# A change to a kernel

A Trainium2 kernel in raw Bass for eight cores. Each change is traced through the code before it is run; then its result is given, and at the end why.

## The inputs

From the reference program:

~~~python
kernel_name = 'mk_sandwich_d1_jaxref_1024_826f98'
def setup_inputs(seed: int = 0):
    np.random.seed(seed)
    _w = jnp.asarray
    def _L0_attn_setup():
        import math
        import jax, jax.numpy as jnp
        import numpy as np
        N_HEAD = 16
        STEP_DIM = 4
        def _make_mask(T):
            m = jnp.tril(jnp.ones((T, T), dtype=jnp.float32))
            cols = jnp.arange(T)
            keep_col = cols % STEP_DIM != STEP_DIM - 1
            return m * keep_col[None, :].astype(jnp.float32)
        key = jax.random.key(seed)
        ks = jax.random.split(key, 9)
        B, T, C = (2, 2048, 1024)
        s = 1.0 / math.sqrt(C)
        return {'x': jax.random.normal(ks[0], (B, T, C), dtype=jnp.float32), 'Wq': jax.random.normal(ks[1], (C, C), dtype=jnp.float32) * s, 'bq': jnp.zeros((C,), dtype=jnp.float32), 'Wk': jax.random.normal(ks[2], (C, C), dtype=jnp.float32) * s, 'bk': jnp.zeros((C,), dtype=jnp.float32), 'Wv': jax.random.normal(ks[3], (C, C), dtype=jnp.float32) * s, 'bv': jnp.zeros((C,), dtype=jnp.float32), 'Wp': jax.random.normal(ks[4], (C, C), dtype=jnp.float32) * s, 'bp': jnp.zeros((C,), dtype=jnp.float32)}
    _L0_attn_in = _L0_attn_setup()
    def _L0_ffn_setup():
        import jax, jax.numpy as jnp
        import numpy as np
        NUM_OPS, B, T, D = (8, 8, 512, 1024)
        key = jax.random.key(seed)
        k1, k2, k3, k4 = jax.random.split(key, 4)
        x = jax.random.normal(k1, (B, T, D), dtype=jnp.float32)
        W = jax.random.normal(k2, (NUM_OPS, D, D), dtype=jnp.float32) * 0.02
        b = jnp.zeros((NUM_OPS, D), dtype=jnp.float32)
        logits = 0.001 * jax.random.normal(k3, (NUM_OPS,), dtype=jnp.float32)
        u = jax.random.uniform(k4, (NUM_OPS,), dtype=jnp.float32, minval=1e-06, maxval=1.0 - 1e-06)
        return {'x': x, 'W': W, 'b': b, 'logits': logits, 'u': u}
    _L0_ffn_in = _L0_ffn_setup()
    _d = {
        "L0_attn_x": _L0_attn_in["x"],
        "L0_attn_Wq": _L0_attn_in["Wq"],
        "L0_attn_bq": _L0_attn_in["bq"],
        "L0_attn_Wk": _L0_attn_in["Wk"],
        "L0_attn_bk": _L0_attn_in["bk"],
        "L0_attn_Wv": _L0_attn_in["Wv"],
        "L0_attn_bv": _L0_attn_in["bv"],
        "L0_attn_Wp": _L0_attn_in["Wp"],
        "L0_attn_bp": _L0_attn_in["bp"],
        "L0_ffn_W": _L0_ffn_in["W"],
        "L0_ffn_b": _L0_ffn_in["b"],
        "L0_ffn_logits": _L0_ffn_in["logits"],
        "L0_ffn_u": _L0_ffn_in["u"],
    }
    _x0 = _d["L0_attn_x"]
    _d["L0_attn_x"] = jax.random.normal(jax.random.fold_in(jax.random.key(seed), 1), (4, 4096, 1024), dtype=_x0.dtype)
    del _x0
    return _d
~~~

## The kernel

This version passes the check below. Parts that the changes do not touch are left out, as marked.

~~~python
import numpy as np
import ml_dtypes
import concourse.bass as bass
import concourse.mybir as mybir
from concourse.bass_utils import run_bass_kernel_spmd
from concourse.bass_core_rust import IndirectOffsetOnAxis
F32 = mybir.dt.float32
BF16 = mybir.dt.bfloat16
I32 = mybir.dt.int32
AF = mybir.ActivationFunctionType
ALU = mybir.AluOpType
AX = mybir.AxisListType
B, T, C, H, D = 4, 4096, 1024, 16, 64
KT = 3072
TQ = 2048
NT = 4
# ... lines 17 to 26 left out
        key = 128 * j + np.arange(128)
# ... lines 28 to 42 left out
FIRST, LAST = [], []
for _t in range(NT):
    for _hp in range(8):
        FIRST.append(len(STEPS) // 2)
        STEPS += [(8 * _t + _hp, parts) for parts in steps_of(_t)]
        LAST.append(len(STEPS) // 2 - 1)
# ... lines 49 to 54 stand in the diff
def unit_us(u):
    return {"K": 1.32, "Q": 1.73, "V": 1.73, "N": 0.4, "C": 0.2, "O": 1.73, "F": 1.73}[u[0]]
def proj_units(n):
    q = [("Q", n, e) for e in range(8)]
    k0, k1 = [[("K", g, e) for e in range(8)] for g in (2 * n, 2 * n + 1)]
    v0, v1 = [[("V", g, sc, eh) for sc in range(3) for eh in range(2)] for g in (2 * n, 2 * n + 1)]
# ... lines 61 to 64 left out
def lead_units():
# ... lines 66 to 68 left out
    v = [("V", g, sc, eh) for g in (0, 1) for sc in range(3) for eh in range(2)]
# ... lines 70 to 74 left out
def post_units():
    o = [[("O", s, eh) for eh in range(2)] for s in range(16)]
    f = [[("F", s, eh) for eh in range(2)] for s in range(16)]
    mid = o[0] + o[1]
# ... lines 79 to 86 stand in the diff
    for u in units:
        n = 8 if u[0] in "KQVOF" else 1
        for c in range(n):
            here = out.setdefault(first + int(count * done / total), [])
            if here and here[-1][0] == u:
                here[-1] = (u, here[-1][1], c + 1)
            else:
                here.append((u, c, c + 1))
            done += unit_us(u) / n
    return out
def whole(u):
    return (u, 0, 8 if u[0] in "KQVOF" else 1)
def step_us(s):
    return sum(w for _, _, w, _ in STEPS[s][1]) / 512
def clock(fills):
    begin, end, now = [], {}, 0.0
    for m in range(NP):
        begin.append(now)
        wide = step_us(2 * m) + step_us(2 * m + 1)
        pe = 0.2 + 0.22 * wide
        for u, c0, c1 in fills.get(m, []):
            pe += unit_us(u) * (c1 - c0) / whole(u)[2]
            end[u] = now + pe
        pe += 0.1 + 0.44 * wide
        now += max(pe, 0.2 + 1.07 * wide)
    begin.append(now)
    return begin, end
# ... lines 114 to 122 left out
TILES = token_tiles()
Q_TILE = [6, 10, 20, 30]
KV_TILE = [0, 3, 14, 17, 24, 27, 34, 37]
def make_order():
    ln = {i: 5.0 + 2.7 * i for i in range(10)}
    lead, end, now = lead_units(), {}, 0.0
    for u in lead:
# ... lines 130 to 132 left out
        end[u] = now
    lead_us = now + 1.0
    ln = {i: x - lead_us for i, x in ln.items()}
    end = {u: x - lead_us for u, x in end.items()}
# ... lines 137 to 147 stand in the diff
    for t in (0, 1):
        q_free, kv_free = end["Q", t + 1, 7], end["V", 2 * t + 2, 2, 1]
        ln.update({Q_TILE[t + 2] + i: max(q_free - 4.0, ln[Q_TILE[t + 2] - 1] + 4.0) + 4.2 * i for i in range(4)})
        ln.update({KV_TILE[2 * t + 4] + i: max(kv_free - 4.0, ln[KV_TILE[2 * t + 4] - 1] + 4.0) + 4.2 * i for i in range(3)})
        ln.update({KV_TILE[2 * t + 5] + i: start[t + 1] - 2.0 + 5.0 * i for i in range(3)})
    pe, dve, act, pool, sp = [], [], [], [], []
    for i, u in enumerate(lead):
        if u[0] == "T":
            pe.append((-200.0 + i, "turnin", u[1]))
        else:
            pe.append((-200.0 + i, "unit", whole(u)))
    for m in range(NP):
        pe.append((m, "qk", m))
# ... lines 161 to 168 stand in the diff
            act.append((x + 0.1, "feature", u[1]))
        elif u[0] in "KQ":
            by_act = (u[1] // 2 if u[0] == "K" else u[1]) < 3
            (act if by_act else dve).append((x + 0.1, "evict", u))
        elif u[0] == "V":
            dve.append((x + 0.1, "evict", u))
        elif u[0] == "N":
            e4 = end[u[1], u[2], 4 * u[3] + 3]
# ... lines 177 to 179 left out
            if u[1:] in (("K", 3, 1), ("K", 5, 1), ("K", 7, 1), ("Q", 0, 1)):
                dve.append((x + 0.6, "bound", u[2] // 2))
        elif u[0] == "C":
            dve.append((x + 0.1, "cmax", u[1]))
# ... lines 184 to 212 stand in the diff
        x = ln[i]
        dve.append((x, "stats", i))
        if i < 10:
            act.append((x + 2.0, "rstd", i))
            dve.append((x + 3.3, "apply", i))
        else:
            act.append((x + 2.4, "rstd", i))
            dve.append((x + 4.3, "apply", i))
            sp.append((x + 5.3, "feature", i))
            if i + 3 < 40:
                sp.append((x + 5.4, "token", i + 3))
    sp.append((-400.0, "consts", 0))
    for i in range(10):
        sp.append((-399.0 + i, "token", i))
    sp.append((-393.5, "consts", 1))
    for i in range(3):
        sp.append((-250.0 + i, "token", 10 + i))
# ... lines 230 to 234 left out
    for m in range(NP):
        for a in range(2):
            x = begin[m] + 0.4 + 1.1 * a
            act.append((x, "exp", 2 * m + a))
            if masked(2 * m + a):
                pool.append((x + 1.1, "mask", 2 * m + a))
# ... lines 241 to 251 stand in the diff
    pool.append((end["V", 7, 2, 1] + 0.5, "bf", 0))
    sp.append((end["V", 7, 2, 1] + 0.5, "biases", 0))
    return [sorted(q, key=lambda item: item[0]) for q in (pe, dve, act, pool, sp)]
PE_Q, DVE_Q, ACT_Q, POOL_Q, SP_Q = make_order()
def numbers(queue, *kinds):
    out = {}
    for _, kind, key in queue:
        if kind in kinds:
            out[key] = len(out) + 1
    return out
UNITS = [part[0] for _, kind, part in PE_Q if kind == "unit" and part[1] == 0]
UNIT_N = {u: i + 1 for i, u in enumerate(UNITS)}
EVD_N = numbers(DVE_Q, "evict")
EVA_N = numbers(ACT_Q, "evict")
SQ_N = numbers(DVE_Q, "square")
SQUARES = list(SQ_N)
NORM_N = numbers(DVE_Q, "norm")
# ... lines 269 to 274 stand in the diff
    xkv_d = nc.dram_tensor("xkv", [KT, C], F32, kind="ExternalInput").ap()
    wq_d = nc.dram_tensor("wq", [C, C], F32, kind="ExternalInput").ap()
    wk_d = nc.dram_tensor("wk", [C, C], F32, kind="ExternalInput").ap()
# ... lines 278 to 287 left out
    out_d = nc.dram_tensor("out", [TQ, C], F32, kind="ExternalOutput").ap()
    zscr_d = nc.dram_tensor("zscr", [32, C], F32, kind="Internal").ap()
# ... lines 290 to 310 left out
    def over(name, shape, dt, home, skip=0):
        return nc.alloc_sbuf_tensor_at(name, shape, dt, offset=place[home] + skip)
    Ksb = sb("Ksb", [128, 8, 8, 384], BF16)
    Vsb = sb("Vsb", [128, 24, 1040], BF16)
    QY = sb("QY", [128, NT, 8, 512], BF16)
    wkb = sb("wkb", [128, 8, C], BF16)
    wqb = sb("wqb", [128, 8, C], BF16)
    wvb = sb("wvb", [128, 8, C], BF16)
# ... lines 319 to 321 left out
    yev = [sb(f"yev{i}", [65, C], F32) for i in range(2)]
    zb = sb("zb", [64, C], F32)
# ... lines 324 to 331 left out
    cst = sb("cst", [128, 2], F32)
# ... lines 333 to 343 left out
    zr = sb("zr", [128, 2, 8], F32)
    zi = sb("zi", [128, 2, 8], F32)
# ... lines 346 to 350 left out
    xs_in = [over(f"xin{i}", [128, C], F32, "Vsb", 18 * 2080 + 4096 * i) for i in range(3)]
    fmQ = over("fmQ", [128, 8, 512], BF16, "Ksb", 6 * 6144)
    xs_lead = xs_in + [over(f"xq{i}", [128, C], F32, "QY", 8192 + 4096 * i) for i in range(6)] + [over("xz", [128, C], F32, "zb")]
    tok = [over(f"tok{i}", [128, C], BF16, "Ksb", 6 * 6144 + 8192 + 2048 * i) for i in range(2)]
    wpb = over("wpb", [128, 8, C], BF16, "wqb")
    wfb = over("wfb", [128, 8, C], BF16, "wkb")
    bpb = over("bpb", [128, C], F32, "wvb")
    bfb = over("bfb", [128, C], F32, "wvb", 4096)
    zf = over("zf", [128, C], F32, "wvb", 8192)
    ff = over("ff", [128, C], F32, "wvb", 12288)
# ... lines 361 to 370 stand in the diff
    s_tok = [sem(f"s_tok{i}") for i in range(3)]
    s_turnin = sem("s_turnin")
    s_feat = sem("s_feat")
# ... lines 374 to 380 left out
    s_bf = sem("s_bf")
    s_bp = sem("s_bp")
# ... lines 383 to 392 left out
    s_unit = sem("s_unit")
# ... lines 394 to 403 left out
    s_exp = sem("s_exp")
    s_mask = sem("s_mask")
    s_pv = sem("s_pv")
    s_ycopy = sem("s_ycopy")
    s_zrow = [sem(f"s_zrow{i}") for i in range(2)]
    s_zinv = sem("s_zinv")
    s_zout = sem("s_zout")
    s_zback = sem("s_zback")
    s_ynorm = sem("s_ynorm")
    s_res = [sem(f"s_res{i}") for i in range(4)]
# ... lines 414 to 418 left out
    s_x1 = sem("s_x1")
# ... lines 420 to 423 left out
    s_ln3 = sem("s_ln3")
    s_turn = [sem(f"s_turn{i}") for i in range(2)]
    s_fadd = sem("s_fadd")
    s_fbn = sem("s_fbn")
    s_fstat = sem("s_fstat")
    s_flog = sem("s_flog")
# ... lines 430 to 435 stand in the diff
            return (s_eva, EVA_N[u]) if u in EVA_N else (s_evd, EVD_N[u])
        if u[0] == "N":
            return s_norm, NORM_N[u]
        if u[0] == "C":
            return s_cmax, u[1] + 1
        return (s_zadd, ZADD_N[u[1:]]) if u[0] == "O" else (s_fadd, FADD_N[u[1:]])
# ... lines 442 to 446 left out
    def turn_bank(i):
        return sps[i % 2][:, (i // 2) % 2, :].bitcast(BF16).rearrange("p (c f) -> p c f", c=8)
    def tensor_engine():
        PE = nc.tensor
        def wait_tiles(first, count):
            if first < 10:
                PE.wait_ge(s_feat, first + count)
            else:
                for i in (first + count - 2, first + count - 1):
                    PE.wait_ge(s_fm[i % 2], 16 * (i // 2 - 4))
        def turnin(i):
            PE.wait_ge(s_apply, i + 1)
            if i >= 4:
                PE.wait_ge(s_feat, i - 3)
            for c in range(8):
                mm = PE.transpose(turn_bank(i)[:, c, :], tok[i % 2][:, 128 * c:128 * c + 128], cbf[:, 160:288])
            mm.then_inc(s_turnin, 1)
        def unit(part):
# ... lines 465 to 467 left out
            if n > 2 and c0 == 0:
                free_sem, free_n = evicted(UNITS[n - 3])
                PE.wait_ge(free_sem, free_n)
            if u[0] == "K":
# ... lines 472 to 476 left out
                for c in range(c0, c1):
                    mm = PE.matmul(ps[:, 0:384], wkb[:, c, 128 * e:128 * e + 128], fm[g % 2][:, c, :],
                                   start=(c == 0), stop=(c == 7))
            elif u[0] == "Q":
# ... lines 481 to 483 left out
                for c in range(c0, c1):
                    if t == 0 and e == 0 and c % 4 == 0:
                        PE.wait_ge(s_w["wq", c // 4], 16)
                    mm = PE.matmul(ps[:], wqb[:, c, 128 * e:128 * e + 128], fmQ[:, c, :],
                                   start=(c == 0), stop=(c == 7))
            elif u[0] == "V":
                _, g, sc, eh = u
                for c in range(c0, c1):
                    if (g, sc, eh) == (0, 0, 0) and c % 4 == 0:
                        PE.wait_ge(s_w["wv", c // 4], 16)
                    mm = PE.matmul(ps[:], fm[g % 2][:, c, 128 * sc:128 * sc + 128],
                                   wvb[:, c, 512 * eh:512 * eh + 512], start=(c == 0), stop=(c == 7))
            elif u[0] == "N":
                w = 384 if u[1] == "K" else 512
                PE.wait_ge(s_sq, SQ_N[u])
                for j in range(4):
                    mm = PE.matmul(ps[32 * j:32 * j + 32, 0:w], cbf[:, 0:32], ksq[:, w * j:w * j + w],
                                   start=True, stop=True, tile_position=(0, 32 * j))
            elif u[0] == "C":
                PE.wait_ge(s_bnd, 4 * (u[1] + 1))
                mm = PE.matmul(ps[:, 0:8], cbf[:, 32:160], prodm[:], start=True, stop=True)
            elif u[0] == "O":
                _, s, eh = u
# ... lines 507 to 509 left out
                for c in range(c0, c1):
                    if s == 0 and eh == 0 and c % 4 == 0:
                        PE.wait_ge(s_w["wp", c // 4], 16)
                    mm = PE.matmul(ps[:], QY[:, t, c, 128 * j:128 * j + 128],
                                   wpb[:, c, 512 * eh:512 * eh + 512], start=(c == 0), stop=(c == 7))
            else:
                _, s, eh = u
                if eh == 0 and c0 == 0:
                    PE.wait_ge(s_turn[s % 2], 16 * (s // 2 + 1))
                for c in range(c0, c1):
                    if s == 0 and eh == 0:
                        PE.wait_ge(s_wf[c], 16)
                    mm = PE.matmul(ps[:], ln3T[s % 2][:, c, :],
# ... lines 523 to 525 left out
        def qk(m):
            for s in (2 * m, 2 * m + 1):
# ... lines 528 to 531 left out
                if s >= 2:
                    PE.wait_ge(s_exp, s - 1)
                for c, n0, w, off in parts:
# ... lines 535 to 537 left out
                    mm = PE.matmul(sps[s % 2][:, 1, off:off + w], Ksb[64:128, g, hp, kc:kc + 128],
                                   QY[64:128, t, hp, n0:n0 + w], start=True, stop=True, tile_position=(64, 0))
                mm.then_inc(s_qk, 1)
        def qk_ready(t):
            for u in (("K", 2 * t, 7), ("K", 2 * t + 1, 7), ("Q", t, 7)):
                ev_sem, ev_n = evicted(u)
                PE.wait_ge(ev_sem, ev_n)
        def pv(m):
            k, _ = STEPS[2 * m]
            t, hp = k // 8, k % 8
            if m == FIRST[k]:
                if hp == 0:
                    PE.wait_ge(s_evd, EVD_N["V", 2 * t + 1, 2, 1])
                if t == 3 and hp == 0:
                    PE.wait_ge(s_fixed, 4)
                if k > 0:
                    PE.wait_ge(s_ycopy, k)
            for s in (2 * m, 2 * m + 1):
                if masked(s):
                    PE.wait_ge(s_mask, MASK_N[s])
                else:
                    PE.wait_ge(s_exp, s + 1)
                _, parts = STEPS[s]
                for c, n0, w, off in parts:
                    first = s == 2 * FIRST[k]
                    final = s == 2 * LAST[k] + 1 and off + w == 428
                    for hd in range(2):
                        h = 2 * hp + hd
                        mm = PE.matmul(yab[0:65, 512 * hd + n0:512 * hd + n0 + w],
# ... lines 567 to 572 stand in the diff
                unit(key)
            elif kind == "turnin":
# ... lines 575 to 582 stand in the diff
            x, st = x_of(i), lnst[:, i % 2, :]
            if i < 10:
                V.wait_ge(s_lead[i], 16)
            else:
                V.wait_ge(s_tok[i % 3], 16 * ((i - 10) // 3 + 1))
            V.bn_stats(out=st[:, 0:6], in_=x[:, 0:512]).then_inc(s_bn, 1)
            V.bn_stats(out=st[:, 6:12], in_=x[:, 512:1024]).then_inc(s_bn, 1)
            V.wait_ge(s_bn, 2 * i + 2)
            V.bn_aggr(out=st[:, 12:14], in_=st[:, 0:12]).then_inc(s_stat, 1)
        def apply(i):
            st = lnst[:, i % 2, :]
# ... lines 594 to 598 left out
            V.tensor_scalar(out=tok[i % 2][:], in0=x_of(i)[:], scalar1=st[:, 12:13], scalar2=st[:, 15:16],
                            op0=ALU.subtract, op1=ALU.mult).then_inc(s_apply, 1)
        def evict(u):
            ps = pj[UNIT_N[u] % 2]
            V.wait_ge(s_unit, UNIT_N[u])
            if u[0] == "V":
                _, g, sc, eh = u
                if u == ("V", 0, 0, 0):
                    V.wait_ge(s_bv, 16)
                dst = Vsb[:, 3 * g + sc, :].rearrange("p (h c) -> p h c", c=65)[:, 8 * eh:8 * eh + 8, 0:64]
                V.tensor_tensor(out=dst, in0=ps[:].rearrange("p (h c) -> p h c", c=64),
                                in1=bvb[:, 512 * eh:512 * eh + 512].rearrange("p (h c) -> p h c", c=64),
                                op=ALU.add).then_inc(s_evd, 1)
            elif u[0] == "K":
                _, g, e = u
                V.tensor_scalar(out=Ksb[:, g, e, :], in0=ps[:, 0:384], scalar1=bkc[:, e:e + 1], scalar2=None,
                                op0=ALU.add).then_inc(s_evd, 1)
# ... lines 616 to 619 left out
        def square(u):
            _, what, n, half = u
            ev_sem, ev_n = evicted((what, n, 4 * half + 3))
# ... lines 623 to 631 left out
        def norm(u):
            _, what, n, half = u
# ... lines 634 to 650 left out
            V.tensor_scalar(out=cc[:], in0=pj[UNIT_N["C", n] % 2][:, 0:8], scalar1=1e-12, scalar2=None,
                            op0=ALU.max).then_inc(s_cmax, 1)
# ... lines 653 to 691 left out
        def zadd(key):
            s, eh = key
# ... lines 694 to 702 left out
        def zstat(s):
            st = zst[:, s % 2, :]
# ... lines 705 to 709 left out
        def x1(s):
            st, xt = zst[:, s % 2, :], xst[:, s % 2, :]
# ... lines 712 to 717 left out
            for eh in range(2):
                V.bn_stats(out=xt[:, 6 * eh:6 * eh + 6], in_=xr[s % 4][:, 512 * eh:512 * eh + 512]).then_inc(s_xbn, 1)
            V.wait_ge(s_xbn, 2 * s + 2)
            V.bn_aggr(out=xt[:, 12:14], in_=xt[:, 0:12]).then_inc(s_xstat, 1)
        def layer3(s):
            xt = xst[:, s % 2, :]
            V.wait_ge(s_xroot, s + 1)
            if s > 0:
                V.wait_ge(s_turn[(s - 1) % 2], 16 * ((s - 1) // 2 + 1))
            V.tensor_scalar(out=ln3[:], in0=xr[s % 4][:], scalar1=xt[:, 12:13], scalar2=xt[:, 15:16],
                            op0=ALU.subtract, op1=ALU.mult).then_inc(s_ln3, 1)
        def fadd(key):
            s, eh = key
            u = ("F", s, eh)
            if u == ("F", 0, 0):
                V.wait_ge(s_bf, 16)
            V.wait_ge(s_unit, UNIT_N[u])
            if s > 0:
                V.wait_ge(s_fin, 2 * s - 1)
            V.tensor_tensor(out=ff[:, 512 * eh:512 * eh + 512], in0=pj[UNIT_N[u] % 2][:],
                            in1=bfb[:, 512 * eh:512 * eh + 512], op=ALU.add).then_inc(s_fadd, 1)
        def fstat(s):
            st = fst[:, s % 2, :]
            for eh in range(2):
                V.wait_ge(s_fadd, FADD_N[s, eh])
                V.bn_stats(out=st[:, 6 * eh:6 * eh + 6], in_=ff[:, 512 * eh:512 * eh + 512]).then_inc(s_fbn, 1)
            V.wait_ge(s_fbn, 2 * s + 2)
            V.bn_aggr(out=st[:, 12:14], in_=st[:, 0:12]).then_inc(s_fstat, 1)
        def final(s):
            st, x = fst[:, s % 2, :], xr[s % 4]
            V.wait_ge(s_froot, s + 1)
            V.scalar_tensor_tensor(out=x[:], in0=ff[:], scalar=st[:, 15:16], in1=x[:],
                                   op0=ALU.mult, op1=ALU.add).then_inc(s_fin, 1)
            V.scalar_tensor_tensor(out=sml[:, s % 4, 1:2], in0=st[:, 12:13], scalar=st[:, 15:16],
                                   in1=sml[:, s % 4, 0:1], op0=ALU.mult, op1=ALU.add).then_inc(s_fin, 1)
# ... lines 753 to 758 stand in the diff
                V.memset(cst[:, 1:2], -LOG8).then_inc(s_fixed, 1)
                V.memset(Vsb[:, 0:18, :].rearrange("p t (h c) -> p (t h) c", c=65)[:, :, 64:65],
                         1.0).then_inc(s_fixed, 1)
# ... lines 762 to 794 left out
            elif kind == "x1":
                x1(key)
            elif kind == "ln3":
                layer3(key)
            elif kind == "fadd":
# ... lines 800 to 807 stand in the diff
            st = lnst[:, i % 2, :]
            A.wait_ge(s_stat, i + 1)
            A.activation(out=st[:, 14:15], in_=st[:, 13:14], func=AF.Ln, bias=cst[:, 0:1],
                         scale=1.0).then_inc(s_logv, 1)
            A.wait_ge(s_logv, i + 1)
            A.activation(out=st[:, 15:16], in_=st[:, 14:15], func=AF.Exp, scale=-0.5).then_inc(s_rstd, 1)
        def feature(i):
            A.wait_ge(s_turnin, i + 1)
            A.activation(out=fm_view(i), in_=turn_bank(i), func=AF.Copy).then_inc(s_feat, 1)
        def zroot(s):
            st = zst[:, s % 2, :]
            A.wait_ge(s_zstat, s + 1)
            A.activation(out=st[:, 14:15], in_=st[:, 13:14], func=AF.Ln, bias=cst[:, 0:1],
                         scale=1.0).then_inc(s_zlog, 1)
            A.wait_ge(s_zlog, s + 1)
            A.activation(out=st[:, 15:16], in_=st[:, 14:15], func=AF.Exp, scale=-0.5).then_inc(s_zroot, 1)
        def x1root(s):
            st = xst[:, s % 2, :]
            A.wait_ge(s_xstat, s + 1)
            A.activation(out=st[:, 14:15], in_=st[:, 13:14], func=AF.Ln, bias=cst[:, 0:1],
                         scale=1.0).then_inc(s_xlog, 1)
            A.wait_ge(s_xlog, s + 1)
            A.activation(out=st[:, 15:16], in_=st[:, 14:15], func=AF.Exp, scale=-0.5).then_inc(s_xroot, 1)
        def froot(s):
            st = fst[:, s % 2, :]
            A.wait_ge(s_fstat, s + 1)
            A.activation(out=st[:, 14:15], in_=st[:, 13:14], func=AF.Ln, bias=cst[:, 0:1],
                         scale=1.0).then_inc(s_flog, 1)
            A.wait_ge(s_flog, s + 1)
            A.activation(out=st[:, 15:16], in_=st[:, 14:15], func=AF.Exp, scale=-0.5).then_inc(s_froot, 1)
        def evict(u):
            ps = pj[UNIT_N[u] % 2]
            if u == ("K", 0, 0):
                A.wait_ge(s_const, 48)
            A.wait_ge(s_unit, UNIT_N[u])
            if u[0] == "K":
                _, g, e = u
                A.activation(out=Ksb[:, g, e, :], in_=ps[:, 0:384], func=AF.Identity,
                             bias=bkc[:, e:e + 1], scale=1.0).then_inc(s_eva, 1)
            else:
                _, t, e = u
                A.activation(out=QY[:, t, e, :], in_=ps[:], func=AF.Identity,
                             bias=bqc[:, e:e + 1], scale=1.0).then_inc(s_eva, 1)
        def croot(n):
            A.wait_ge(s_cmax, n + 1)
            A.activation(out=cc[:], in_=cc[:], func=AF.Ln).then_inc(s_clog, 1)
            A.wait_ge(s_clog, n + 1)
            A.activation(out=cc[:], in_=cc[:], func=AF.Exp, scale=0.5, bias=cst[:, 1:2]).then_inc(s_croot, 1)
        def exp(s):
            k, parts = STEPS[s]
            wide = sum(w for _, _, w, _ in parts)
            if s == 2 * FIRST[k] and k % 8 == 0:
                A.wait_ge(s_negc, k // 8 + 1)
            A.wait_ge(s_qk, s + 1)
            if s >= 4:
# ... lines 863 to 868 stand in the diff
                A.activation(out=gt[:, 0:1], in_=cst[:, 0:1], func=AF.Ln).then_inc(s_warm, 1)
            elif kind == "feature":
                feature(key)
            elif kind == "gumbel":
                A.wait_ge(s_lu, 16)
                A.wait_ge(s_warm, 1)
                A.activation(out=gt[:, 0:8], in_=lub[:, 8:16], func=AF.Ln).then_inc(s_gum, 1)
                A.wait_ge(s_gum, 1)
                A.activation(out=gt[:, 8:16], in_=gt[:, 0:8], func=AF.Ln, scale=-1.0).then_inc(s_gum, 1)
# ... lines 878 to 883 left out
            elif kind == "exp":
                exp(key)
            elif kind == "zroot":
# ... lines 887 to 894 stand in the diff
            G.dma_start(out=dst[:, :, 512 * h:512 * h + 512],
                        in_=src[:, 512 * h:512 * h + 512].rearrange("(c p) f -> p c f", p=128)
                        ).then_inc(s_w[name, h], 16)
        def mask(s):
            k, parts = STEPS[s]
            G.wait_ge(s_exp, s + 1)
            for i, (c, _, _, off) in enumerate(parts):
                j = c - 6 * (k // 8)
                view = Pr[:, s % 4, :, off:off + BAND]
                op = G.tensor_tensor(out=view, in0=view, in1=mk[:, j:j + 1, :].broadcast_to([128, 2, BAND]),
                                     op=ALU.mult)
            op.then_inc(s_mask, 1)
        def load_rows(name, dst, src, h):
# ... lines 908 to 913 stand in the diff
                load("wk", wkb, wk_d, 1)
                G.wait_ge(s_w["wk", 1], 16)
                load_rows("wq", wqb, wq_d, 0)
                load_rows("wq", wqb, wq_d, 1)
                G.wait_ge(s_w["wq", 0], 16)
                load_rows("wv", wvb, wv_d, 0)
                load_rows("wv", wvb, wv_d, 1)
                G.dma_start(out=mk[:].rearrange("p j f -> p (j f)"), in_=mk_d).then_inc(s_mk, 16)
# ... lines 922 to 927 stand in the diff
                load_rows("wp", wpb, wp_d, 1)
            elif kind == "wf":
                G.wait_ge(s_sel, 8)
                G.wait_ge(s_unit, UNIT_N["K", 7, 7])
                for c in range(8):
                    G.indirect_dma_start(out=wfb[:, c, :], out_offset=None, in_=wf_d,
                                         in_offset=IndirectOffsetOnAxis(gcol[:, c:c + 1], 0)
                                         ).then_inc(s_wf[c], 16)
            else:
                G.wait_ge(s_unit, UNIT_N["V", 7, 2, 1])
                G.indirect_dma_start(out=bfb[:], out_offset=None, in_=bf_d,
                                     in_offset=IndirectOffsetOnAxis(gidx[:, 0:1], 0)).then_inc(s_bf, 16)
    def sync_engine():
        S = nc.sync
        def token(i):
            what, row, _, _ = TILES[i]
            src = xkv_d if what == "kv" else xq_d
            if i < 10:
                if i == 3:
                    S.wait_ge(s_lead[0], 16)
                if i == 6:
                    S.wait_ge(s_w["wk", 1], 16)
                S.dma_start(out=x_of(i)[:], in_=src[row:row + 128, :]).then_inc(s_lead[i], 16)
            else:
                if i == 10:
                    S.wait_ge(s_w["wq", 1], 16)
                S.wait_ge(s_apply, i - 2 if i >= 13 else i % 3 + 1)
                S.dma_start(out=x_of(i)[:], in_=src[row:row + 128, :]).then_inc(s_tok[i % 3], 16)
        def feature(i):
            what, row, slot, _ = TILES[i]
            S.wait_ge(s_apply, i + 1)
            if what == "q" and row >= 512:
                S.wait_ge(s_unit, UNIT_N["Q", row // 512 - 1, 7])
            if what == "kv" and row >= 768:
                S.wait_ge(s_unit, UNIT_N["V", row // 384 - 2, 2, 1])
            S.dma_start(out=fm_view(i), in_=tok[i % 2][:], transpose=True).then_inc(s_fm[i % 2], 16)
        for _, kind, key in SP_Q:
            if kind == "token":
                token(key)
            elif kind == "consts" and key == 0:
                S.dma_start(out=cbf[:], in_=cbf_c).then_inc(s_cbf, 16)
            elif kind == "consts":
                S.dma_start(out=lub[:], in_=lu_d[0].partition_broadcast(128)).then_inc(s_lu, 16)
                S.dma_start(out=cfs[:], in_=cf_c).then_inc(s_const, 16)
                S.dma_start(out=bqc[:], in_=bq_d).then_inc(s_const, 16)
                S.dma_start(out=bkc[:], in_=bk_d).then_inc(s_const, 16)
                S.dma_start(out=bvb[:], in_=bv_d[0].partition_broadcast(128)).then_inc(s_bv, 16)
            elif kind == "feature":
                feature(key)
            elif kind == "zrow":
                S.wait_ge(s_ycopy, key + 1)
                S.dma_start(out=zr[:, key % 2, :], in_=yev[key % 2][64:65, :]).then_inc(s_zrow[key % 2], 16)
            elif kind == "zout":
                S.wait_ge(s_zinv, key + 1)
                S.dma_start(out=zscr_d[key].rearrange("(p f) -> p f", p=128),
                            in_=zi[:, key % 2, :]).then_inc(s_zout, 16)
            elif kind == "zback":
                S.wait_ge(s_zout, 16 * (key + 1))
                if key > 0:
                    S.wait_ge(s_ynorm, 2 * key)
                S.dma_start(out=zb[:], in_=zscr_d[key].partition_broadcast(64)).then_inc(s_zback, 16)
            elif kind == "biases":
                S.wait_ge(s_unit, UNIT_N["V", 7, 2, 1])
                S.dma_start(out=bpb[:], in_=bp_d[0].partition_broadcast(128)).then_inc(s_bp, 16)
            elif kind == "resid":
                if key == 0:
                    S.wait_ge(s_unit, UNIT_N["V", 7, 2, 1])
                if key >= 4:
# ... lines 996 to 1010 stand in the diff
    pool_engine()
    sync_engine()
    return nc
# ... lines 1014 to 1041 left out
    for core in range(8):
# ... lines 1043 to 1054 left out
    for core in range(8):
# ... lines 1056 to 1058 left out
~~~

## The check

Each version is built for the chip and then run in the instruction-level simulator with its race detector on. The run must end, and the outputs must be finite and agree with the reference within bounds. A version can fail by a data race, a semaphore race, a deadlock, NaN or inf, wrong values, a read of memory that it has not written, or a refusal by the build. The simulator fills memory that was never written with NaN and refuses most reads of bytes that still belong to an earlier tile.

## Change 1, to the kernel above

~~~diff
--- before.py
+++ after.py
@@ -49,6 +49,7 @@
 NP = len(STEPS) // 2
 BASE = [FIRST[8 * t] for t in range(NT)]
 COUNT = [LAST[8 * t + 7] + 1 - FIRST[8 * t] for t in range(NT)]
+TAIL = [12, 13, 14, 15]
 def masked(s):
     k, parts = STEPS[s]
     return parts[0][0] >= 6 * (k // 8)
@@ -79,8 +80,7 @@
     for s in range(2, 12):
         mid += o[s] + f[s - 2]
     mid += f[10] + f[11]
-    end = o[12] + o[13] + o[14] + f[12] + o[15] + f[13] + f[14] + f[15]
-    return mid, end
+    return mid
 def spread(units, first, count):
     total = sum(unit_us(u) for u in units)
     out, done = {}, 0.0
@@ -137,11 +137,9 @@
     fills = {}
     for t in range(3):
         fills.update(spread(proj_units(t + 1), BASE[t], COUNT[t] * 0.94))
-    mid, last = post_units()
-    fills.update(spread(mid, BASE[3] + 1, COUNT[3] * 0.98))
+    fills.update(spread(post_units(), BASE[3] + 1, COUNT[3] * 0.98))
     begin, fill_end = clock(fills)
     end.update(fill_end)
-    end.update({u: begin[NP] + 17.0 + 2 * i for i, u in enumerate(last)})
     start = [begin[BASE[t]] for t in range(NT)] + [begin[NP]]
     ln.update({10 + i: end["Q", 0, 7] - 2.0 + 4.0 * i for i in range(4)})
     ln.update({14 + i: end["V", 1, 1, 1] + 4.0 * i for i in range(6)})
@@ -161,8 +159,9 @@
         for i, u in enumerate(fills.get(m, [])):
             pe.append((m + 0.1 + 0.01 * i, "unit", u))
         pe.append((m + 1.5, "pv", m))
-    for i, u in enumerate(last):
-        pe.append((NP + 2.0 + i, "unit", whole(u)))
+    for i, s in enumerate(TAIL):
+        pe.append((NP + 2.0 + 0.1 * i, "tailo", s))
+        pe.append((NP + 3.0 + 0.1 * i, "tailf", s))
     squared = z_free = f_free = -200.0
     for u, x in end.items():
         if u[0] == "T":
@@ -184,29 +183,27 @@
             act.append((x + 0.6, "croot", u[1]))
             dve.append((x + 1.4, "negc", u[1]))
         elif u[0] == "O":
-            late = 1.0 if x < start[4] else 0.4
             x = max(x, z_free)
             dve.append((x + 0.2, "zadd", u[1:]))
             if u[2] == 1:
-                z_free = x + 1.2 + 5.6 * late
+                z_free = x + 1.2 + 5.6
                 dve.append((x + 1.2, "zstat", u[1]))
-                act.append((x + 1.2 + 4.0 * late, "zroot", u[1]))
-                dve.append((x + 1.2 + 5.5 * late, "x1", u[1]))
-                act.append((x + 1.2 + 10.0 * late, "x1root", u[1]))
-                dve.append((x + 1.2 + 11.5 * late, "ln3", u[1]))
-                sp.append((x + 1.2 + 12.5 * late, "turn", u[1]))
+                act.append((x + 1.2 + 4.0, "zroot", u[1]))
+                dve.append((x + 1.2 + 5.5, "x1", u[1]))
+                act.append((x + 1.2 + 10.0, "x1root", u[1]))
+                dve.append((x + 1.2 + 11.5, "ln3", u[1]))
+                sp.append((x + 1.2 + 12.5, "turn", u[1]))
         elif u[0] == "F":
-            late = 1.0 if x < start[4] else 0.4
             x = max(x, f_free)
             dve.append((x + 0.2, "fadd", u[1:]))
             if u[2] == 1:
-                f_free = x + 1.2 + 6.1 * late
+                f_free = x + 1.2 + 6.1
                 dve.append((x + 1.2, "fstat", u[1]))
-                act.append((x + 1.2 + 4.0 * late, "froot", u[1]))
-                dve.append((x + 1.2 + 6.0 * late, "final", u[1]))
-                sp.append((x + 1.2 + 9.0 * late, "store", u[1]))
+                act.append((x + 1.2 + 4.0, "froot", u[1]))
+                dve.append((x + 1.2 + 6.0, "final", u[1]))
+                sp.append((x + 1.2 + 9.0, "store", u[1]))
                 if u[1] + 4 < 16:
-                    sp.append((x + 1.2 + 12.0 * late, "resid", u[1] + 4))
+                    sp.append((x + 1.2 + 12.0, "resid", u[1] + 4))
     for s in range(4):
         sp.append((start[3] - 1.0 + 0.01 * s, "resid", s))
     for i in range(40):
@@ -241,11 +238,27 @@
     for k in range(32):
         x = begin[LAST[k] + 2] if LAST[k] + 2 <= NP else begin[NP] + 1.0
         dve.append((x, "ycopy", k))
-        sp.append((x + 1.4, "zrow", k))
+        by = sp if k < 31 else act
+        by.append((x + 1.4, "zrow", k))
         dve.append((x + 4.2, "zinv", k))
-        sp.append((x + 4.6, "zout", k))
-        sp.append((x + 7.6, "zback", k))
+        by.append((x + 4.6, "zout", k))
+        by.append((x + 7.6, "zback", k))
         dve.append((x + 13.5, "ynorm", k))
+    at = begin[NP] + 16.0
+    z_at, x_at, f_at, last_at = [0.0, 1.4, 5.2, 9.0], [2.8, 6.6, 10.4, 12.8], [15.2, 18.6, 22.0, 26.0], [17.4, 21.0, 24.5, 28.3]
+    for j, s in enumerate(TAIL):
+        dve.append((at + z_at[j], "tailz", s))
+        act.append((at + z_at[j] + 1.4, "tailzroot", s))
+        dve.append((at + x_at[j], "tailx", s))
+        act.append((at + x_at[j] + 2.4, "tailln", s))
+        sp.append((at + x_at[j] + 4.5, "turn", s))
+        dve.append((at + f_at[j], "tailfs", s))
+        act.append((at + f_at[j] + 1.4, "tailfroot", s))
+        dve.append((at + last_at[j], "taillast", s))
+        act.append((at + last_at[j] + 0.6, "tailout", s))
+        sp.append((at + last_at[j] + 1.2, "tailstore", s))
+    for i in range(3):
+        pool.append((begin[FIRST[30]] + 1.0 + 9.0 * i, "biasrow", i))
     pool.append((-400.0, "weights", 0))
     pool.append((end["Q", 3, 7] + 0.5, "wp", 0))
     pool.append((end["K", 7, 7] + 0.5, "wf", 0))
@@ -269,6 +282,7 @@
 MASK_N = numbers(POOL_Q, "mask")
 ZADD_N = numbers(DVE_Q, "zadd")
 FADD_N = numbers(DVE_Q, "fadd")
+BROWS = 16
 def build_nc():
     nc = bass.Bass("TRN2", target_bir_lowering=False, dynamic_dma_scratch_size=2048)
     xq_d = nc.dram_tensor("xq", [TQ, C], F32, kind="ExternalInput").ap()
@@ -361,10 +375,17 @@
     xr = [over(f"xr{i}", [128, C], F32, "fmA", 4096 * i) for i in range(3)] + [over("xr3", [128, C], F32, "ksq")]
     ln3 = over("ln3", [128, C], BF16, "bvb")
     ln3T = [over("ln3Ta", [128, 8, 128], BF16, "bvb", 2048), ln3Tb]
+    brow = [over(f"brow{i}", [128, C], BF16, "QY", 2048 * i) for i in range(2)]
+    bsel = over("bsel", [128, 128], BF16, "QY", 4096)
+    tst = over("tst", [128, 4, 64], F32, "QY", 4608)
+    brest = [over(f"brest{i}", [128, C], F32, "QY", 8192 + 4096 * i) for i in range(2)]
+    ln3t = [ln3, over("ln3t", [128, C], BF16, "wvb", 8192)]
     fm = [fmA, fmB, fmQ]
     sps = [nc.alloc_psum_tensor(f"sps{i}", [128, 2, 512], F32) for i in range(2)]
     yab = nc.alloc_psum_tensor("yab", [128, 1024], F32)
-    pj = [nc.alloc_psum_tensor(f"pj{i}", [128, 512], F32) for i in range(2)]
+    pjs = nc.alloc_psum_tensor("pj", [128, 2, 512], F32)
+    pj = [pjs[:, i, :] for i in range(2)]
+    tail_ps = [pjs[:], sps[0][:], sps[1][:], yab[:].rearrange("p (a f) -> p a f", a=2)]
     def sem(name):
         return nc.alloc_semaphore(name=name)
     s_lead = [sem(f"s_lead{i}") for i in range(10)]
@@ -430,6 +451,25 @@
     s_froot = sem("s_froot")
     s_fin = sem("s_fin")
     s_done = sem("s_done")
+    s_brow = sem("s_brow")
+    s_ot = sem("s_ot")
+    s_ft = sem("s_ft")
+    s_tzbn = sem("s_tzbn")
+    s_tzst = sem("s_tzst")
+    s_tzlog = sem("s_tzlog")
+    s_tzroot = sem("s_tzroot")
+    s_tx = sem("s_tx")
+    s_txbn = sem("s_txbn")
+    s_txst = sem("s_txst")
+    s_txlog = sem("s_txlog")
+    s_txroot = sem("s_txroot")
+    s_tln = sem("s_tln")
+    s_tfbn = sem("s_tfbn")
+    s_tfst = sem("s_tfst")
+    s_tflog = sem("s_tflog")
+    s_tfroot = sem("s_tfroot")
+    s_tfin = sem("s_tfin")
+    s_tdone = sem("s_tdone")
     s_out = [sem(f"s_out{i}") for i in range(4)]
     def evicted(u):
         if u[0] in "KQV":
@@ -567,6 +607,48 @@
                                        Vsb[:, c, 65 * h:65 * h + 65], Pr[:, s % 4, hd, off:off + w],
                                        start=first, stop=final)
             mm.then_inc(s_pv, 1)
+        def tail_begin(s, eh):
+            bank = tail_ps[s - 12][:, eh, :]
+            PE.matmul(bank, bsel[:], brow[0][:, 512 * eh:512 * eh + 512], start=True, stop=False)
+            for c in range(7):
+                PE.matmul(bank, QY[:, 3, c, 128 * (s - 12):128 * (s - 11)],
+                          wpb[:, c, 512 * eh:512 * eh + 512], start=False, stop=False)
+        def tail_end(s, eh):
+            PE.matmul(tail_ps[s - 12][:, eh, :], QY[:, 3, 7, 128 * (s - 12):128 * (s - 11)],
+                      wpb[:, 7, 512 * eh:512 * eh + 512], start=False, stop=True).then_inc(s_ot, 1)
+        def tail_o(s):
+            if s == 12:
+                PE.wait_ge(s_brow, BROWS)
+                PE.wait_ge(s_ynorm, 62)
+                for u in UNITS[-2:]:
+                    ev_sem, ev_n = evicted(u)
+                    PE.wait_ge(ev_sem, ev_n)
+            if s == 13:
+                PE.wait_ge(s_exp, 2 * NP - 1)
+            if s == 14:
+                PE.wait_ge(s_exp, 2 * NP)
+            if s == 15:
+                PE.wait_ge(s_ycopy, 32)
+            tail_begin(s, 0)
+            if s < 15:
+                tail_begin(s, 1)
+            else:
+                PE.wait_ge(s_ynorm, 64)
+                for r in (12, 13, 14):
+                    tail_end(r, 0)
+                    tail_end(r, 1)
+                tail_end(15, 0)
+                tail_begin(15, 1)
+                tail_end(15, 1)
+        def tail_f(s):
+            PE.wait_ge(s_turn[s % 2], 16 * (s // 2 + 1))
+            for eh in range(2):
+                bank = tail_ps[s - 12][:, eh, :]
+                PE.matmul(bank, bsel[:], brow[1][:, 512 * eh:512 * eh + 512], start=True, stop=False)
+                for c in range(8):
+                    mm = PE.matmul(bank, ln3T[s % 2][:, c, :], wfb[:, c, 512 * eh:512 * eh + 512],
+                                   start=False, stop=(c == 7))
+                mm.then_inc(s_ft, 1)
         PE.wait_ge(s_cbf, 16)
         for _, kind, key in PE_Q:
             if kind == "unit":
@@ -575,8 +657,12 @@
                 turnin(key)
             elif kind == "qk":
                 qk(key)
-            else:
+            elif kind == "pv":
                 pv(key)
+            elif kind == "tailo":
+                tail_o(key)
+            else:
+                tail_f(key)
     def vector_engine():
         V = nc.vector
         def stats(i):
@@ -753,6 +839,43 @@
             V.wait_ge(s_fin, 2 * s + 2)
             V.tensor_scalar(out=x[:], in0=x[:], scalar1=sml[:, s % 4, 1:2], scalar2=None,
                             op0=ALU.subtract).then_inc(s_done, 1)
+        def tail_z(s):
+            j = s - 12
+            for eh in range(2):
+                V.wait_ge(s_ot, 2 * j + eh + 1)
+                V.bn_stats(out=tst[:, j, 6 * eh:6 * eh + 6], in_=tail_ps[j][:, eh, :]).then_inc(s_tzbn, 1)
+            V.wait_ge(s_tzbn, 2 * j + 2)
+            V.bn_aggr(out=tst[:, j, 12:14], in_=tst[:, j, 0:12]).then_inc(s_tzst, 1)
+        def tail_x(s):
+            j = s - 12
+            x, st = xr[s % 4][:].rearrange("p (a f) -> p a f", a=2), tst[:, j, :]
+            V.wait_ge(s_tzroot, j + 1)
+            V.wait_ge(s_res[s % 4], 16 * (s // 4 + 1))
+            V.scalar_tensor_tensor(out=x, in0=tail_ps[j], scalar=st[:, 15:16], in1=x,
+                                   op0=ALU.mult, op1=ALU.add).then_inc(s_tx, 1)
+            V.tensor_tensor(out=st[:, 48:49], in0=st[:, 12:13], in1=st[:, 15:16], op=ALU.mult).then_inc(s_tx, 1)
+            V.wait_ge(s_tx, 2 * j + 1)
+            for eh in range(2):
+                V.bn_stats(out=st[:, 16 + 6 * eh:22 + 6 * eh], in_=x[:, eh, :]).then_inc(s_txbn, 1)
+            V.wait_ge(s_txbn, 2 * j + 2)
+            V.bn_aggr(out=st[:, 28:30], in_=st[:, 16:28]).then_inc(s_txst, 1)
+            V.wait_ge(s_txst, 2 * j + 1)
+            V.tensor_scalar(out=st[:, 49:50], in0=st[:, 28:29], scalar1=-1.0, scalar2=None,
+                            op0=ALU.mult).then_inc(s_txst, 1)
+        def tail_fs(s):
+            j = s - 12
+            for eh in range(2):
+                V.wait_ge(s_ft, 2 * j + eh + 1)
+                V.bn_stats(out=tst[:, j, 32 + 6 * eh:38 + 6 * eh], in_=tail_ps[j][:, eh, :]).then_inc(s_tfbn, 1)
+            V.wait_ge(s_tfbn, 2 * j + 2)
+            V.bn_aggr(out=tst[:, j, 44:46], in_=tst[:, j, 32:44]).then_inc(s_tfst, 1)
+        def tail_last(s):
+            j, x = s - 12, xr[s % 4]
+            V.wait_ge(s_tfroot, 3 * j + 1)
+            for eh in range(2):
+                half = x[:, 512 * eh:512 * eh + 512]
+                V.scalar_tensor_tensor(out=half, in0=tail_ps[j][:, eh, :], scalar=tst[:, j, 47:48], in1=half,
+                                       op0=ALU.mult, op1=ALU.add).then_inc(s_tfin, 1)
         for _, kind, key in DVE_Q:
             if kind == "fixed":
                 V.memset(cst[:, 0:1], EPS).then_inc(s_fixed, 1)
@@ -800,8 +923,16 @@
                 fadd(key)
             elif kind == "fstat":
                 fstat(key)
-            else:
+            elif kind == "final":
                 final(key)
+            elif kind == "tailz":
+                tail_z(key)
+            elif kind == "tailx":
+                tail_x(key)
+            elif kind == "tailfs":
+                tail_fs(key)
+            else:
+                tail_last(key)
     def scalar_engine():
         A = nc.scalar
         def rstd(i):
@@ -863,6 +994,50 @@
                 A.wait_ge(s_pv, s // 2 - 1)
             A.activation(out=Pr[:, s % 4, :, 0:wide], in_=sps[s % 2][:, :, 0:wide], func=AF.Exp,
                          bias=negc[:, k:k + 1], scale=0.125).then_inc(s_exp, 1)
+        def tail_zroot(s):
+            st = tst[:, s - 12, :]
+            A.wait_ge(s_tzst, s - 11)
+            A.activation(out=st[:, 14:15], in_=st[:, 13:14], func=AF.Ln, bias=cst[:, 0:1],
+                         scale=1.0).then_inc(s_tzlog, 1)
+            A.wait_ge(s_tzlog, s - 11)
+            A.activation(out=st[:, 15:16], in_=st[:, 14:15], func=AF.Exp, scale=-0.5).then_inc(s_tzroot, 1)
+        def tail_ln(s):
+            j, st = s - 12, tst[:, s - 12, :]
+            A.wait_ge(s_txst, 2 * j + 2)
+            A.activation(out=st[:, 30:31], in_=st[:, 29:30], func=AF.Ln, bias=cst[:, 0:1],
+                         scale=1.0).then_inc(s_txlog, 1)
+            A.wait_ge(s_txlog, j + 1)
+            A.activation(out=st[:, 31:32], in_=st[:, 30:31], func=AF.Exp, scale=-0.5).then_inc(s_txroot, 1)
+            A.wait_ge(s_txroot, 2 * j + 1)
+            A.activation(out=st[:, 50:51], in_=st[:, 49:50], func=AF.Identity,
+                         scale=st[:, 31:32]).then_inc(s_txroot, 1)
+            if s == 13:
+                A.wait_ge(s_x1, 23)
+            else:
+                A.wait_ge(s_turn[(s - 2) % 2 if s > 12 else 1], 16 * (6 if s == 12 else (s - 2) // 2 + 1))
+            A.wait_ge(s_txroot, 2 * j + 2)
+            A.activation(out=ln3t[s % 2][:], in_=xr[s % 4][:], func=AF.Identity, bias=st[:, 50:51],
+                         scale=st[:, 31:32]).then_inc(s_tln, 1)
+        def tail_froot(s):
+            j, st = s - 12, tst[:, s - 12, :]
+            A.wait_ge(s_tfst, j + 1)
+            A.activation(out=st[:, 46:47], in_=st[:, 45:46], func=AF.Ln, bias=cst[:, 0:1],
+                         scale=1.0).then_inc(s_tflog, 1)
+            A.wait_ge(s_tflog, j + 1)
+            A.activation(out=st[:, 47:48], in_=st[:, 46:47], func=AF.Exp, scale=-0.5).then_inc(s_tfroot, 1)
+            A.wait_ge(s_tfroot, 3 * j + 1)
+            A.activation(out=st[:, 51:52], in_=st[:, 44:45], func=AF.Identity, bias=st[:, 48:49],
+                         scale=st[:, 47:48]).then_inc(s_tfroot, 1)
+            A.wait_ge(s_tfroot, 3 * j + 2)
+            A.activation(out=st[:, 52:53], in_=st[:, 51:52], func=AF.Identity, scale=-1.0).then_inc(s_tfroot, 1)
+        def tail_out(s):
+            j, x = s - 12, xr[s % 4]
+            A.wait_ge(s_tfroot, 3 * j + 3)
+            for eh in range(2):
+                half = x[:, 512 * eh:512 * eh + 512]
+                A.wait_ge(s_tfin, 2 * j + eh + 1)
+                A.activation(out=half, in_=half, func=AF.Identity, bias=tst[:, j, 52:53],
+                             scale=1.0).then_inc(s_tdone, 1)
         for _, kind, key in ACT_Q:
             if kind == "warm":
                 A.wait_ge(s_fixed, 2)
@@ -887,8 +1062,27 @@
                 zroot(key)
             elif kind == "x1root":
                 x1root(key)
-            else:
+            elif kind == "froot":
                 froot(key)
+            elif kind == "zrow":
+                A.wait_ge(s_ycopy, key + 1)
+                A.dma_start(out=zr[:, key % 2, :], in_=yev[key % 2][64:65, :]).then_inc(s_zrow[key % 2], 16)
+            elif kind == "zout":
+                A.wait_ge(s_zinv, key + 1)
+                A.dma_start(out=zscr_d[key].rearrange("(p f) -> p f", p=128),
+                            in_=zi[:, key % 2, :]).then_inc(s_zout, 16)
+            elif kind == "zback":
+                A.wait_ge(s_zout, 16 * (key + 1))
+                A.wait_ge(s_ynorm, 2 * key)
+                A.dma_start(out=zb[:], in_=zscr_d[key].partition_broadcast(64)).then_inc(s_zback, 16)
+            elif kind == "tailzroot":
+                tail_zroot(key)
+            elif kind == "tailln":
+                tail_ln(key)
+            elif kind == "tailfroot":
+                tail_froot(key)
+            else:
+                tail_out(key)
     def pool_engine():
         G = nc.gpsimd
         def load(name, dst, src, h):
@@ -908,6 +1102,33 @@
             G.dma_start(out=dst[:, 4 * h:4 * h + 4, :],
                         in_=src[512 * h:512 * h + 512, :].rearrange("(c p) f -> p c f", p=128)
                         ).then_inc(s_w[name, h], 16)
+        def bias_row(i):
+            n, b, row, rest = 6 * i, (bpb, bfb)[i], brow[i], brest[i]
+            G.wait_ge((s_bp, s_bf)[i], 16)
+            if i == 0:
+                G.wait_ge(s_unit, UNIT_N["O", 7, 1])
+            else:
+                G.wait_ge(s_brow, 6)
+            G.tensor_copy(out=row[:], in_=b[:]).then_inc(s_brow, 1)
+            G.wait_ge(s_brow, n + 1)
+            G.tensor_tensor(out=rest[:], in0=b[:], in1=row[:], op=ALU.subtract).then_inc(s_brow, 1)
+            G.wait_ge(s_brow, n + 2)
+            G.tensor_copy(out=row[32:64, :], in_=rest[32:64, :]).then_inc(s_brow, 1)
+            G.wait_ge(s_brow, n + 3)
+            G.tensor_copy(out=row[64:128, :], in_=rest[64:128, :]).then_inc(s_brow, 1)
+            G.wait_ge(s_brow, n + 4)
+            G.tensor_tensor(out=rest[64:128, :], in0=rest[64:128, :], in1=row[64:128, :],
+                            op=ALU.subtract).then_inc(s_brow, 1)
+            G.wait_ge(s_brow, n + 5)
+            G.tensor_copy(out=row[64:128, :], in_=rest[64:128, :]).then_inc(s_brow, 1)
+            G.wait_ge(s_brow, n + 6)
+        def bias_select():
+            G.wait_ge(s_brow, 12)
+            G.memset(bsel[:], 0.0).then_inc(s_brow, 1)
+            for i, p in enumerate((0, 32, 64)):
+                G.wait_ge(s_brow, 13 + i)
+                G.memset(bsel[p:p + 1, :], 1.0).then_inc(s_brow, 1)
+            G.wait_ge(s_brow, BROWS)
         for _, kind, key in POOL_Q:
             if kind == "weights":
                 load("wk", wkb, wk_d, 0)
@@ -922,6 +1143,11 @@
                 G.wait_ge(s_mk, 16)
             elif kind == "mask":
                 mask(key)
+            elif kind == "biasrow":
+                if key < 2:
+                    bias_row(key)
+                else:
+                    bias_select()
             elif kind == "wp":
                 G.wait_ge(s_unit, UNIT_N["Q", 3, 7])
                 load_rows("wp", wpb, wp_d, 0)
@@ -996,15 +1222,26 @@
                     S.wait_ge(s_out[key % 4], 16 * (key // 4))
                 S.dma_start(out=xr[key % 4][:], in_=xq_d[128 * key:128 * key + 128, :]).then_inc(s_res[key % 4], 16)
             elif kind == "turn":
-                S.wait_ge(s_ln3, key + 1)
-                if key >= 2:
+                if key < 12:
+                    S.wait_ge(s_ln3, key + 1)
+                else:
+                    S.wait_ge(s_tln, key - 11)
+                if key >= 14:
+                    S.wait_ge(s_ft, 2 * (key - 13))
+                elif key >= 2:
                     S.wait_ge(s_unit, UNIT_N["F", key - 2, 1])
-                S.dma_start(out=ln3T[key % 2][:], in_=ln3[:], transpose=True).then_inc(s_turn[key % 2], 16)
+                staged = ln3 if key < 12 else ln3t[key % 2]
+                S.dma_start(out=ln3T[key % 2][:], in_=staged[:], transpose=True).then_inc(s_turn[key % 2], 16)
+            elif kind == "tailstore":
+                for eh in range(2):
+                    S.wait_ge(s_tdone, 2 * (key - 12) + eh + 1)
+                    S.dma_start(out=out_d[128 * key:128 * key + 128, 512 * eh:512 * eh + 512],
+                                in_=xr[key % 4][:, 512 * eh:512 * eh + 512]).then_inc(s_out[key % 4], 16)
             else:
                 S.wait_ge(s_done, key + 1)
                 S.dma_start(out=out_d[128 * key:128 * key + 128, :], in_=xr[key % 4][:]).then_inc(s_out[key % 4], 16)
         for i in range(4):
-            S.wait_ge(s_out[i], 64)
+            S.wait_ge(s_out[i], 80)
     tensor_engine()
     vector_engine()
     scalar_engine()
~~~

### Trace

1. The diff, hunk by hunk.
- `TAIL = [12, 13, 14, 15]` is added.
- `post_units` returns only `mid`; O and F units 12 to 15 leave `UNITS`.
- `make_order` drops `last`; PE gets `tailo` and `tailf`.
- The `late` factor goes; mid-unit times are otherwise the same.
- `zrow`, `zout`, `zback` for k = 31 move to ACT; tail items go on DVE, ACT, SP; three `biasrow` items go on Pool.
- `BROWS = 16`.
- New names over `QY`: `brow` (bytes 0, 2048), `bsel` (4096), `tst` (4608), `brest` (8192, 12288); `ln3t[1]` over `wvb`+8192; `pj` becomes one two-bank tensor; `tail_ps` = pj, sps0, sps1, yab.
- Nineteen new semaphores.
- PE: `tail_begin`, `tail_end`, `tail_o`, `tail_f`.
- DVE: `tail_z`, `tail_x`, `tail_fs`, `tail_last`.
- ACT: `tail_zroot`, `tail_ln`, `tail_froot`, `tail_out`, three DMAs.
- Pool: `bias_row`, `bias_select`.
- SP: `turn` changed, `tailstore` added, final `s_out` wait 80.

2. Are the `QY` overlays free when Pool writes them? One t slab of `QY` is 8·512·2 = 8192 bytes. `brow`, `bsel`, `tst` (4608 to 5632) lie in t = 0; `brest` (8192 to 16384) lies in t = 1. The last readers of slabs 0 and 1 are O units with s = 0 to 7. `bias_row(0)` has `G.wait_ge(s_unit, UNIT_N["O", 7, 1])`, and the Trainium skill, PSUM — Partial Sum Buffer, states that matmuls complete in program order. `bias_row(1)` waits `s_brow` 6 and `bias_select` waits 12. `tst` is first written in `tail_z`, behind `s_ot`, behind PE's `s_brow` 16. The line that sets t for O units is left out. Closed by the `s_unit` wait.

3. Pool counts. Each `bias_row` makes six increments: 1 to 6, then 7 to 12. `bias_select` makes 13, then 14, 15, 16 = `BROWS`. Every op waits for the one before. Partition starts are 0, 32, 64; operands are SBUF only. `bsel` has ones in rows 0, 32, 64, so the first matmul sums the high, middle and low bf16 parts of the bias. Every byte of `brow` and `bsel` is written before PE reads it. Pool position: `begin[FIRST[30]] + 1.0`, while O(7,1) is unit 26 of 48 in `mid`, near 54% of t = 3, before k = 30 at 75%. No cycle with the masks.

4. PSUM banks in `tail_o`. pj: waits `evicted` of F(11,0) and F(11,1), DVE's last reads. sps0: `2*NP - 1` covers step 2NP−2, parity 0. sps1: `2*NP` covers the last exp. yab: `s_ycopy` 32. `s_ynorm` 62 covers c = 0 to 6 of t = 3 (k = 24 to 30, two increments each, as `S.wait_ge(s_ynorm, 2 * key)` shows); 64 covers c = 7. Each group owns one bank with one `start=True`. `s_ot` order: (12,0)=1, (12,1)=2, up to (14,1)=6, (15,0)=7, (15,1)=8, which matches `2*j + eh + 1`. While DVE reads (15,0), PE writes (15,1), the other bank.

5. `tail_f(s)` overwrites `tail_ps[j]`. Its wait on `s_turn[s % 2]` (112, 112, 128, 128) follows `s_tln`, which follows `s_txst` 2j+2, which follows `s_tx` 2j+1, the last read of that PSUM. SP's `s_ft` 2 for turn 14 and 4 for turn 15 free `ln3T`. These chains hold.

6. ACT's z DMAs for k = 31. `zout(31)` starts after `s_zinv` 32. Could it share `s_zout` in flight with SP's `zout(30)`? SP's `zback(30)` waits 496; `ynorm(30)` sits at begin[LAST[30]+2]+13.5 on DVE, `zinv(31)` at begin[NP]+5.2. A k in t = 3 spans about ten pairs of more than 2 each, so `ynorm(30)` comes first; its body is left out. `zback(31)` waits 512 and `s_ynorm` 62. No cycle is shown: `ynorm(31)` at +14.5 precedes `tailz` at +16.

7. `tail_ln` and the staging buffers. s = 12 waits `s_turn[1]` 96, turn 11, the last reader of `ln3`. s = 14 waits `s_turn[0]` 112, s = 15 waits `s_turn[1]` 112. s = 13 writes over `zf` after `s_x1` 23; the `x1` increments are left out, so that constant cannot be checked. DVE's `s_txst` gives 2j+1, 2j+2; ACT's `s_tfroot` gives three per j; the waits agree.

8. `st[:, 48:49]`, written on DVE by the op that makes `s_tx` 2j+2. Who waits for it? `tail_x` waits only `s_tx` 2j+1, and no line waits for 2j+2 of the same j. The reader is ACT in `tail_froot`, `bias=st[:, 48:49]`, behind `s_tfst` j+1. For j = 0, 1, 2 the next `tail_x` waits `s_tx` 3, 5, 7, which passes 2, 4, 6; tailx(15) at 12.8 precedes tailfs(12) at 15.2, so those are covered. For j = 3 increment 8 is never waited for. The order then rests on later DVE ops, such as the `bn_aggr` that raises `s_tfst`. The Trainium skill, VectorE: DVE Perf Modes, warns of same-engine reads after writes but says one intervening op removes the hazard; many ops and waits on later ops intervene here. `final` has the same shape but waits `s_fin` 2s+2; here the explicit wait on that increment is missing, and waits on later DVE ops back it. A possible report, not a certain fault.

9. `xr` in the tail. `tail_x` waits `s_res` 16·(3+1) = 64, resid 12 to 15, issued after stores 8 to 11. `tail_last` rewrites x: ACT's read in `tail_ln` is ordered by `s_tln`, turn, `s_ft`, `s_tfst`, `s_tfroot`. `tail_out` half 0 on ACT and `tail_last` half 1 on DVE touch disjoint SBUF columns. `s_out[i]`: three stores (48) plus two halves (32) = 80.

10. SP order. Is resid 15 queued before turn 12? F(11,1) ends near begin[NP]; the `f_free` chain adds 7.3 per s, and resid 15 falls at x+13.2. Turn 12 is at begin[NP]+23.3, so x for F(11) must be below about +10. F(10), F(11) end `mid` back to back at 98% of t = 3, giving x near -1; resid 15 lands near +12. Even if later, turn 12 and 13 do not need resid 15, and `final(11)` precedes the tail on DVE. No deadlock follows.

11. PSUM readers in the tail. ACT reads only SBUF there; each DVE op has one PSUM input. `tail_x` reads two banks in one instruction, which the Trainium skill, Advanced Engine Details and Errata, allows on trn2. Values: out = x + z·rstd + f·rstd − (zmean·rstd + fmean·rstd), as in `final`.

12. Weighing. Counts, banks and first writes close. The riskiest access is ACT's read of `st[:, 48:49]` for j = 3, ordered through waits on later DVE ops such as `A.wait_ge(s_tfst, j + 1)` and DVE's in-order queue; next is `s_x1` 23, whose source is left out. The forecast is a pass, with a data race as the likeliest alternative.

Verdict before the run: it passes the check (chance of passing: 60 in 100).

### Result

The version passed the check. It also gave the right result on a Trainium2 chip.

## Why change 1 passed

A near version failed with a data race:

~~~text
RaceCondition: Serialization hazard (Pool instruction with Q7 core 0 writing SBUF partitions 64-79 then Pool instruction with Q7 core 4 writing SBUF partitions 64-79): the earlier instruction is Pool instruction #218 and engine Pool is only synchronized with Pool instructions through #217 when the current instruction issues; two Q7 cores both reading, or both writing, the same 16 SBUF partitions at the same time can corrupt data and hang the Pool engine (seen on trn2 hardware). Make the Pool engine wait for the earlier instruction's completion before it issues the current one.
Earlier instruction:
[cut]
~~~

From that version to this one:

~~~diff
--- before.py
+++ after.py
@@ -1122,4 +1122,5 @@
             G.wait_ge(s_brow, n + 5)
             G.tensor_copy(out=row[64:128, :], in_=rest[64:128, :]).then_inc(s_brow, 1)
+            G.wait_ge(s_brow, n + 6)
         def bias_select():
             G.wait_ge(s_brow, 12)
@@ -1128,4 +1129,5 @@
                 G.wait_ge(s_brow, 13 + i)
                 G.memset(bsel[p:p + 1, :], 1.0).then_inc(s_brow, 1)
+            G.wait_ge(s_brow, BROWS)
         for _, kind, key in POOL_Q:
             if kind == "weights":
~~~

The weak place is the Pool queue, where the three `biasrow` items are sorted among `mask` items. The rule is in the Trainium skill, GPSIMD Engine Reference: consecutive Pool instructions are not a barrier between Q7 cores. The message extends it from reads after writes to two cores both reading, or both writing, the same 16 partitions, whatever the tensors.

The last op of `bias_row`, `G.tensor_copy(out=row[64:128, :], in_=rest[64:128, :])`, starts at partition 64. The message puts Q7 core 0 on partitions 64-79 for the earlier instruction, which is the memset of `bsel[64:65, :]`: it is the only new Pool op starting at partition 64 that has no wait behind it in the near version. The later one, core 4 on 64-79, is likely the next `mask` op over all 128 partitions, which waits only on `s_exp`. On trn2 this has been seen to corrupt data and hang the engine, as the message says; this near version was not run on a chip.

`G.wait_ge(s_brow, n + 6)` (6, then 12) holds Pool until that copy completes. `G.wait_ge(s_brow, BROWS)` (16) does the same after the memset of `bsel[64:65, :]`; dropping it alone is not run. In the earlier kernel consecutive `mask` ops need no such wait, likely because each covers all partitions, so every core keeps its own 16.

The trace in hindsight. Step 3 counted `s_brow` correctly (1 to 6, 7 to 12, 13 to 16) and covered the waits between the new Pool ops, but it never examined the trailing wait `BROWS` against the following `mask`, the risk the near version exposed. Step 12 ranked `st[:, 48:49]` first instead; the detector did not report it for j = 3. Steps 2, 6 and 7 rested on left-out lines (t for O units, the `ynorm` body, `s_x1` 23), and step 10 on estimated times. The pass settles these for the simulated run; the one chip run also gave right values.

To carry over. When new Pool instructions on a partition sub-range that starts off partition 0, such as `[64:128]`, are inserted into a Pool queue, check that the last one is followed by a wait that covers its completion or an explicit drain before the next, unrelated Pool instruction issues, even if the two touch different tensors.
